# A change to a kernel

A Trainium2 kernel in Tile for eight cores. Each change is traced through the code before it is run; then its result is given, and at the end why.

## The inputs

From the reference program:

~~~python
kernel_name = 'mk_xattn_ffn_d1_seqx_r4_57e658'
~~~

The reference program's inputs, by name, type and shape, before any split over the cores:

~~~text
x: bfloat16 [4, 512, 256]
ctx_1024: bfloat16 [4, 1601, 256]
L0_xattn_Wq: bfloat16 [256, 256]
L0_xattn_bq: bfloat16 [256]
L0_xattn_Wk: bfloat16 [256, 256]
L0_xattn_bk: bfloat16 [256]
L0_xattn_Wv: bfloat16 [256, 256]
L0_xattn_bv: bfloat16 [256]
L0_xattn_Wo: bfloat16 [256, 256]
L0_xattn_bo: bfloat16 [256]
L0_ffn_gate_w: bfloat16 [8, 256]
L0_ffn_w_up: bfloat16 [8, 768, 256]
L0_ffn_w_down: bfloat16 [8, 256, 384]
L0_ffn_sg_gate: bfloat16 [384, 256]
L0_ffn_sg_up: bfloat16 [384, 256]
L0_ffn_sg_down: bfloat16 [256, 384]
~~~

## The kernel

This version passes the check below.

~~~python
from concourse import bass, mybir
from concourse.masks import make_identity
F32 = mybir.dt.float32
BF = mybir.dt.bfloat16
I32 = mybir.dt.int32
ACTF = mybir.ActivationFunctionType
ALU = mybir.AluOpType
def input_shard_spec():
    b = ("core_a", "core_b")
    return {"x": (b, None, None), "ctx_1024": (b, None, None)}
def kernel(tc, ins, outs):
    nc = tc.nc
    out = outs[0]
    x_d = ins["x"]
    ctx_d = ins["ctx_1024"]
    import contextlib
    with contextlib.ExitStack() as st:
        cst = st.enter_context(tc.sbuf_pool(name="cst", bufs=1))
        wk = st.enter_context(tc.sbuf_pool(name="wk", bufs=2))
        hp = st.enter_context(tc.sbuf_pool(name="hp", bufs=3))
        po = st.enter_context(tc.psum_pool(name="po", bufs=1))
        pa = contextlib.ExitStack()
        ps = pa.enter_context(tc.psum_pool(name="ps", bufs=3))
        ET = mybir.EngineType
        startup = contextlib.ExitStack()
        startup.enter_context(tc.manual_schedule(engines={ET.Pool, ET.PE, ET.DVE, ET.Activation}))
        warm = cst.tile([128, 512], BF, name="warm")
        nc.vector.memset(warm[:], 0.0)
        par_v = nc.vector.snap(nc.vector.partition_id() & 1)
        xa = cst.tile([128, 2, 2, 256], BF, name="xa")
        nc.sync.dma_start(out=xa[:], in_=x_d[0].rearrange("(t p two) d -> p t two d", t=2, p=128, two=2))
        ctxT = cst.tile([128, 2, 512], BF, name="ctxT")
        wnat = {}
        def load_w(n, eng):
            t = cst.tile([128, 2, 256], BF, name="nat" + n)
            eng.dma_start(out=t[:], in_=ins["L0_xattn_" + n].rearrange("(c p) d -> p c d", p=128))
            wnat[n] = t
        load_w("Wk", nc.sync)
        load_w("Wq", nc.sync)
        load_w("Wv", nc.sync)
        nc.sync.dma_start_transpose(out=ctxT[:], in_=ctx_d[0, 0:512, :])
        bqkv = cst.tile([128, 3, 2], BF, name="bqkv")
        bo_bc = cst.tile([128, 256], BF, name="bo_bc")
        gate_n = cst.tile([8, 256], BF, name="gate_n")
        WoT = cst.tile([128, 2, 256], BF, name="WoT")
        nc.sync.dma_start_transpose(out=WoT[:], in_=ins["L0_xattn_Wo"][:, :])
        nc.sync.dma_start(out=bo_bc[:], in_=ins["L0_xattn_bo"][None, :].to_broadcast([128, 256]))
        nc.sync.dma_start(out=gate_n[:], in_=ins["L0_ffn_gate_w"][:, :])
        def load_b(i, n):
            nc.gpsimd.dma_start(out=bqkv[:, i, :], in_=ins["L0_xattn_" + n].rearrange("(c p) -> p c", p=128))
        acw = cst.tile([128, 1], F32, name="acw")
        nc.vector.memset(acw[:], 0.0)
        nc.scalar.activation(out=acw[:], in_=acw[:], func=ACTF.Exp)
        hm = cst.tile([128, 8], F32, name="hm")
        nc.gpsimd.memset(hm[:], 1.0)
        nc.gpsimd.affine_select(out=hm[:], in_=hm[:], compare_op=ALU.is_ge, fill=0.0, base=0,
                                pattern=[[-16, 8]], channel_multiplier=1)
        nc.gpsimd.affine_select(out=hm[:], in_=hm[:], compare_op=ALU.is_ge, fill=0.0, base=15,
                                pattern=[[16, 8]], channel_multiplier=-1)
        hmB = cst.tile([128, 8, 128], BF, name="hmB")
        nc.vector.tensor_copy(out=hmB[:], in_=hm[:].unsqueeze(2).to_broadcast([128, 8, 128]))
        ident = cst.tile([128, 128], BF, name="ident")
        make_identity(nc, ident[:])
        mhalf = cst.tile([128, 2], F32, name="mhalf")
        nc.gpsimd.memset(mhalf[:], -0.5)
        load_b(0, "bk")
        load_b(1, "bq")
        M01 = cst.tile([128, 2, 64], BF, name="M01")
        nc.gpsimd.memset(M01[:], 1.0)
        nc.gpsimd.affine_select(out=M01[:], in_=M01[:], compare_op=ALU.is_ge, fill=0.0, base=0,
                                pattern=[[1, 2], [2, 64]], channel_multiplier=-1)
        PT = [cst.tile([128, 16, 256], BF, name="PT0"), cst.tile([128, 16, 512], BF, name="PT1")]
        V1 = cst.tile([128, 4, 16, 17], BF, name="V1")
        nc.vector.memset(V1[:, :, :, 16:17], 1.0)
        wg, wu, wd = [], [], []
        guT = cst.tile([128, 2, 384], BF, name="sgT")
        uuT = cst.tile([128, 2, 384], BF, name="suT")
        ddT = cst.tile([128, 3, 256], BF, name="sdT")
        nc.sync.dma_start_transpose(out=guT[:], in_=ins["L0_ffn_sg_gate"][:, :])
        nc.sync.dma_start_transpose(out=uuT[:], in_=ins["L0_ffn_sg_up"][:, :])
        nc.sync.dma_start_transpose(out=ddT[:], in_=ins["L0_ffn_sg_down"][:, :])
        wg.append(guT[:, :, :]); wu.append(uuT[:, :, :]); wd.append(ddT[:, :, :])
        upv = ins["L0_ffn_w_up"].rearrange("e r d -> (e r) d")
        dnv = ins["L0_ffn_w_down"].rearrange("e r d -> (e r) d")
        for e in range(0, 8, 2):
            upT = cst.tile([128, 2, 1536], BF, name=f"upT{e}")
            dnT = cst.tile([128, 3, 512], BF, name=f"dnT{e}")
            nc.sync.dma_start_transpose(out=upT[:], in_=upv[e * 768:(e + 2) * 768, :])
            nc.sync.dma_start_transpose(out=dnT[:], in_=dnv[e * 256:(e + 2) * 256, :])
            for k in range(2):
                wg.append(upT[:, :, k * 768:k * 768 + 384])
                wu.append(upT[:, :, k * 768 + 384:k * 768 + 768])
                wd.append(dnT[:, :, k * 256:(k + 1) * 256])
        def layernorm(src, dst, tag):
            mv = wk.tile([128, 2], F32, name="mv", tag="mv" + tag)
            st6 = wk.tile([128, 6], F32, name="st", tag="st" + tag)
            nc.vector.bn_stats(out=st6[:], in_=src)
            yield
            nc.vector.bn_aggr(out=mv[:], in_=st6[:])
            ve = wk.tile([128, 1], F32, name="ve", tag="ve" + tag)
            nc.vector.tensor_scalar(out=ve[:], in0=mv[:, 1:2], scalar1=1e-5, scalar2=None, op0=ALU.add)
            rstd = wk.tile([128, 1], F32, name="rstd", tag="rs" + tag)
            nc.gpsimd.tensor_tensor(out=rstd[:], in0=ve[:], in1=mhalf[:, 0:1], op=ALU.pow)
            yield
            nc.vector.tensor_scalar(out=dst, in0=src, scalar1=mv[:, 0:1], scalar2=rstd[:],
                                    op0=ALU.subtract, op1=ALU.mult)
            yield
        pw = ps.tile([128, 512], F32, name="pw", tag="s")
        def fill(n):
            for _ in range(n):
                nc.tensor.matmul(pw[:], warm[:, 0:128], warm[:], start=True, stop=True)
        WT = {"Wo": WoT}
        def wtrans(n, eng):
            p = ps.tile([128, 2, 256], BF, name="ptr", tag="s")
            for c in range(2):
                for o in range(2):
                    nc.tensor.transpose(p[:, c, o * 128:(o + 1) * 128], wnat[n][:, o, c * 128:(c + 1) * 128], ident[:])
            t = cst.tile([128, 2, 256], BF, name="T" + n)
            if eng is nc.scalar:
                nc.scalar.copy(out=t[:], in_=p[:])
            else:
                nc.vector.tensor_copy(out=t[:], in_=p[:])
            WT[n] = t
        KT = cst.tile([128, 2, 512], BF, name="KT")
        QTs = cst.tile([128, 2, 2, 128], BF, name="QTs")
        QTm = cst.tile([128, 2, 2, 8, 128], BF, name="QTm")
        b32 = cst.tile([128, 2, 2], F32, name="b32")
        def kproj(o):
            p = ps.tile([128, 512], F32, name="pk", tag="s")
            for c in range(2):
                nc.tensor.matmul(p[:], WT["Wk"][:, c, o * 128:(o + 1) * 128], ctxT[:, c, :], start=c == 0, stop=c == 1)
            nc.scalar.activation(out=KT[:, o, :], in_=p[:], func=ACTF.Identity, bias=b32[:, 0, o:o + 1])
        v_t = {}
        def vevac(kt2, eng):
            (eng.copy if eng is nc.scalar else eng.tensor_copy)(
                out=V1[:, 2 * kt2:2 * kt2 + 2, :, 0:16], in_=v_t[kt2][:].rearrange("p k (h d) -> p k h d", h=16))
        def vproj(kt2):
            p = (po if kt2 else ps).tile([128, 2, 256], F32, name="pv", tag="m" if kt2 else "s")
            for k in range(2):
                kt = kt2 * 2 + k
                for c in range(2):
                    nc.tensor.matmul(p[:, k, :], ctxT[:, c, kt * 128:(kt + 1) * 128], WT["Wv"][:, c, :], start=c == 0, stop=c == 1)
            v_t[kt2] = p
        xn = cst.tile([128, 2, 256], BF, name="xn")
        xnT = cst.tile([128, 2, 2, 128], BF, name="xnT")
        xsel = [xa[:, t, bass.ds(par_v, 1), :][:, 0, :] for t in range(2)]
        pq = [None, None]
        def xtrans(t):
            p = (po if t else ps).tile([128, 2, 128], BF, name="pxt", tag="m" if t else "s")
            for c in range(2):
                nc.tensor.transpose(p[:, c, :], xn[:, t, c * 128:(c + 1) * 128], ident[:])
            nc.vector.tensor_copy(out=xnT[:, t, :, :], in_=p[:])
        def qproj(t):
            pq[t] = (po if t else ps).tile([128, 2, 128], F32, name="pq", tag="m" if t else "s")
            for o in range(2):
                for c in range(2):
                    nc.tensor.matmul(pq[t][:, o, :], WT["Wq"][:, c, o * 128:(o + 1) * 128], xnT[:, t, c, :], start=c == 0, stop=c == 1)
        def qs(t, o):
            nc.vector.tensor_scalar(out=QTs[:, t, o, :], in0=pq[t][:, o, :], scalar1=b32[:, 1, o:o + 1], scalar2=0.25,
                                    op0=ALU.add, op1=ALU.mult)
        def qm(t, o, m0):
            nc.vector.tensor_tensor(out=QTm[:, t, o, m0:m0 + 4, :], in0=QTs[:, t, o, None, :].to_broadcast([128, 4, 128]),
                                    in1=hmB[:, m0:m0 + 4, :], op=ALU.mult)
        fill(4)
        pw = ps.tile([128, 512], F32, name="pw2", tag="s")
        fill(2)
        ln0 = layernorm(xsel[0], xn[:, 0, :], "a0")
        ln1 = layernorm(xsel[1], xn[:, 1, :], "a1")
        next(ln0)
        next(ln0)
        load_b(2, "bv")
        wtrans("Wk", nc.vector)
        wtrans("Wq", nc.scalar)
        next(ln0)
        next(ln1)
        wtrans("Wv", nc.scalar)
        xtrans(0)
        next(ln1)
        nc.vector.tensor_copy(out=b32[:], in_=bqkv[:, 0:2, :])
        kproj(0)
        qproj(0)
        qs(0, 0)
        qs(0, 1)
        qm(0, 0, 0)
        kproj(1)
        nc.gpsimd.memset(PT[0][:, :, 0:64], 0.0)
        par_p = nc.gpsimd.snap(nc.gpsimd.partition_id() & 1)
        bvT = cst.tile([128, 2, 128], BF, name="bvT")
        nc.gpsimd.tensor_copy(out=bvT[:], in_=bqkv[:, 2, :].unsqueeze(2).to_broadcast([128, 2, 128]))
        nc.gpsimd.memset(PT[1][:, :, 0:64], 0.0)
        xb = cst.tile([128, 2, 256], F32, name="xb")
        for t in range(2):
            nc.gpsimd.tensor_tensor(out=xb[:, t, :], in0=xa[:, t, bass.ds(par_p, 1), :][:, 0, :], in1=bo_bc[:], op=ALU.add)
        o_ps = [None, None]
        s_t = {}
        def korder(t):
            return [1, 0] if t == 0 else [3, 2, 0, 1]
        def heads(t, i):
            return slice(4 * i, 4 * i + 4) if t == 0 else slice(2 * i, 2 * i + 2)
        def scores(t, i):
            s = ps.tile([128, 2, 512], F32, name="s", tag="s")
            s_t[t, i] = s
            for n, kt in enumerate(korder(t)):
                lo = 64 if n == 0 else 0
                c0, c1 = max(0, 128 * n - 64), 128 * n + 64
                for g in range(2):
                    h = (4 * i + 2 * g) if t == 0 else 2 * i + g
                    c, m = h // 8, h % 8
                    lhs = KT[:, c, kt * 128:(kt + 1) * 128]
                    if t == 0:
                        nc.tensor.matmul(s[:, g, 0:384].rearrange("p (h q) -> p h q", h=2)[:, :, c0:c1], lhs,
                                         QTm[:, 0, c, m:m + 2, lo:128], start=True, stop=True)
                    else:
                        nc.tensor.matmul(s[:, g, c0:c1], lhs, QTm[:, 1, c, m, lo:128], start=True, stop=True)
        def soft(t, i):
            s = s_t.pop((t, i))
            P = PT[t][:, heads(t, i), :]
            if t == 0:
                nc.scalar.activation(out=P[:, :, 64:256].rearrange("p (g h) q -> p g h q", g=2),
                                     in_=s[:, :, 0:384].rearrange("p g (h q) -> p g h q", h=2), func=ACTF.Exp)
            else:
                nc.scalar.activation(out=P[:, :, 64:512], in_=s[:, :, 0:448], func=ACTF.Exp)
            D = P[:, :, 64:192].rearrange("p h (b q) -> p h b q", b=2)
            (nc.gpsimd if t else nc.vector).tensor_tensor(out=D, in0=D, in1=M[:, None, None, :].to_broadcast([128, 4 - 2 * t, 2, 64]),
                                                          op=ALU.mult)
        def pv(t, i):
            ko = korder(t)
            for h in range(16)[heads(t, i)]:
                for n, kt in enumerate(ko):
                    nc.tensor.matmul(o_ps[t][:, h, :], PT[t][:, h, 128 * n:128 * n + 128], V1[:, kt, h, :],
                                     start=n == 0, stop=n == len(ko) - 1)
        x1 = [None, None]
        xT = [None, None]
        xh = [None, None]
        xs = [None, None]
        gT = cst.tile([128, 2, 8], BF, name="gT")
        def gate_trans():
            p = po.tile([128, 2, 8], BF, name="pg", tag="m")
            for c in range(2):
                nc.tensor.transpose(p[:, c, :], gate_n[:, c * 128:(c + 1) * 128], ident[0:8, 0:8])
            nc.vector.tensor_scalar(out=gT[:], in0=p[:], scalar1=-1.0, scalar2=None, op0=ALU.mult)
        safe = cst.tile([128, 2], BF, name="safe")
        def post(t, On=None):
            if On is None:
                o = o_ps[t]
                r = wk.tile([128, 16], F32, name="r", tag=f"r{t}")
                nc.vector.reciprocal(out=r[:], in_=o[:, :, 16])
                yield "r"
                On = wk.tile([128, 16, 16], BF, name="On", tag=f"On{t}")
                nc.vector.tensor_tensor(out=On[:], in0=o[:, :, 0:16], in1=r[:].unsqueeze(2).to_broadcast([128, 16, 16]), op=ALU.mult)
                ge = wk.tile([128, 16], F32, name="ge", tag=f"ge{t}")
                nc.vector.tensor_scalar(out=ge[:], in0=r[:], scalar1=1e-25, scalar2=None, op0=ALU.is_ge)
                nc.vector.scalar_tensor_tensor(out=ge[:], in0=r[:], scalar=1e25, in1=ge[:], op0=ALU.is_le, op1=ALU.mult,
                                               accum_out=safe[:, t:t + 1])
                yield "On"
            p = po.tile([128, 2, 128], BF, name="pOT", tag="m")
            Of = On[:].rearrange("p h d -> p (h d)")
            for c in range(2):
                nc.tensor.transpose(p[:, c, :], Of[:, c * 128:(c + 1) * 128], ident[:])
            OT = wk.tile([128, 2, 128], BF, name="OT", tag=f"OT{t}")
            nc.vector.tensor_copy(out=OT[:], in_=p[:])
            yield "OT"
            p = po.tile([128, 256], F32, name="pwo", tag="m")
            for c in range(2):
                nc.tensor.matmul(p[:], bvT[:, c, :], WT["Wo"][:, c, :], start=c == 0, stop=False)
            for c in range(2):
                nc.tensor.matmul(p[:], OT[:, c, :], WT["Wo"][:, c, :], start=False, stop=c == 1)
            x1[t] = cst.tile([128, 256], F32, name=f"x1_{t}")
            nc.vector.tensor_tensor(out=x1[t][:], in0=p[:], in1=xb[:, t, :], op=ALU.add)
            yield "x1"
            x2 = cst.tile([128, 256], BF, name=f"x2_{t}")
            ln = layernorm(x1[t][:], x2[:], f"b{t}")
            next(ln)
            yield "bn"
            next(ln)
            yield "aggr"
            next(ln)
            yield "x2"
            p = po.tile([128, 2, 128], BF, name="px2", tag="m")
            for c in range(2):
                nc.tensor.transpose(p[:, c, :], x2[:, c * 128:(c + 1) * 128], ident[:])
            xT[t] = cst.tile([128, 2, 128], BF, name=f"xT{t}")
            xh[t] = cst.tile([128, 2, 128], BF, name=f"xh{t}")
            nc.vector.tensor_copy(out=xT[t][:], in_=p[:])
            yield "xT"
            nc.vector.tensor_scalar(out=xh[t][:], in0=xT[t][:], scalar1=0.5, scalar2=None, op0=ALU.mult)
            yield "xh"
            p = po.tile([128, 8], F32, name="plg", tag="m")
            for c in range(2):
                nc.tensor.matmul(p[:], xT[t][:, c, :], gT[:, c, :], start=c == 0, stop=c == 1)
            mx = wk.tile([128, 8], F32, name="mx", tag=f"mx{t}")
            nc.vector.max(out=mx[:], in_=p[:])
            ex = wk.tile([128, 8], F32, name="ex", tag=f"ex{t}")
            nc.scalar.activation(out=ex[:], in_=p[:], func=ACTF.Exp, bias=mx[:, 7:8], scale=-1.0)
            yield "max"
            em = wk.tile([128, 8], F32, name="em", tag=f"em{t}")
            sm = wk.tile([128, 1], F32, name="sm", tag=f"sm{t}")
            nc.vector.scalar_tensor_tensor(out=em[:], in0=p[:], scalar=mx[:, 6:7], in1=ex[:], op0=ALU.is_le, op1=ALU.mult,
                                           accum_out=sm[:])
            rs = wk.tile([128, 1], F32, name="rsm", tag=f"rsm{t}")
            nc.vector.reciprocal(out=rs[:], in_=sm[:])
            yield "em"
            comb = wk.tile([128, 8], F32, name="comb", tag=f"cb{t}")
            nc.vector.tensor_scalar(out=comb[:], in0=em[:], scalar1=rs[:], scalar2=0.5, op0=ALU.mult, op1=ALU.mult)
            yield "comb"
            D = wk.tile([128, 8, 128], BF, name="D", tag=f"D{t}")
            xs[t] = cst.tile([128, 2, 8, 128], BF, name=f"xs{t}")
            for q in range(2):
                for e in range(4 * q, 4 * q + 4):
                    nc.vector.tensor_scalar(out=D[:, e, :], in0=ident[:], scalar1=comb[:, e:e + 1], scalar2=None, op0=ALU.mult)
                yield "D"
                for c in range(2):
                    p = pf.tile([128, 512], F32, name="pxs", tag="gu")
                    nc.tensor.matmul(p[:], x2[:, c * 128:(c + 1) * 128],
                                     D[:, 4 * q:4 * q + 4, :].rearrange("p e q -> p (e q)"), start=True, stop=True)
                    ov = xs[t][:, c, 4 * q:4 * q + 4, :].rearrange("p e q -> p (e q)")
                    if c == 1 or t == 0:
                        nc.vector.tensor_copy(out=ov, in_=p[:])
                    else:
                        nc.scalar.copy(out=ov, in_=p[:])
                yield "xs"
        y_all = cst.tile([128, 2, 256], BF, name="y_all")
        y_ps = [None, None]
        h_t = {}
        g_t = {}
        def gu(t, e):
            ss = [pf.tile([128, 512], F32, name="ff", tag="gu") for b in range(2)]
            for b, (w, rhs) in enumerate(((wg[e], xT[t][:]), (wu[e], xh[t][:] if e == 0 else xs[t][:, :, e - 1, :]))):
                for h in range(3):
                    for c in range(2):
                        nc.tensor.matmul(ss[b][:, h * 128:(h + 1) * 128], w[:, c, h * 128:(h + 1) * 128], rhs[:, c, :],
                                         start=c == 0, stop=c == 1)
            th = hp.tile([128, 384], BF, name="th", tag="th")
            nc.scalar.activation(out=th[:], in_=ss[0][:, 0:384], func=ACTF.Tanh, scale=0.5)
            ub = hp.tile([128, 384], BF, name="ub", tag="ub")
            nc.scalar.copy(out=ub[:], in_=ss[1][:, 0:384])
            g_t[t, e] = ss[0], th, ub
        def glu1(t, e):
            g, th, ub = g_t.pop((t, e))
            a = hp.tile([128, 384], BF, name="a", tag="a")
            nc.vector.scalar_tensor_tensor(out=a[:], in0=th[:], scalar=1.0, in1=g[:, 0:384], op0=ALU.add, op1=ALU.mult)
            g_t[t, e] = a, ub
        def glu2(t, e):
            a, ub = g_t.pop((t, e))
            hh = hp.tile([128, 384], BF, name="hh", tag="hh")
            nc.vector.tensor_tensor(out=hh[:], in0=a[:], in1=ub[:], op=ALU.mult)
            h_t[t, e] = hh
        def down(t, e):
            if e == 0:
                y_ps[t] = po.tile([128, 256], F32, name="y", tag="oy")
            hh = h_t.pop((t, e))
            for h in range(3):
                nc.tensor.matmul(y_ps[t][:], hh[:, h * 128:(h + 1) * 128], wd[e][:, h, :],
                                 start=e == 0 and h == 0, stop=e == 8 and h == 2)
            if e == 8:
                nc.vector.tensor_tensor(out=y_all[:, t, :], in0=y_ps[t][:], in1=x1[t][:], op=ALU.add)
        ones = cst.tile([128, 2], BF, name="ones")
        nc.gpsimd.memset(ones[:], 1.0)
        def count_safe():
            p = po.tile([1, 2], F32, name="pcnt", tag="m")
            nc.tensor.matmul(p[:], ones[:, 0:1], safe[:], start=True, stop=True)
            n_safe = cst.tile([1, 1], I32, name="n_safe")
            with nc.allow_low_precision("counts"):
                nc.vector.reduce_sum(out=n_safe[:], in_=p[:], axis=mybir.AxisListType.X)
            return nc.values_load(n_safe[0:1, 0:1], engines=[ET.PE, ET.DVE, ET.Activation, ET.Pool], min_val=0, max_val=6000)
        def exact_attention(t):
            nk = 256 * (t + 1)
            am = cst.tile([128, 2, 512], F32, name="am")
            nc.gpsimd.memset(am[:], 0.0)
            nc.gpsimd.affine_select(out=am[:], in_=am[:], compare_op=ALU.is_ge, fill=-3e38, base=256 * t,
                                    pattern=[[1, 2], [-1, 512]], channel_multiplier=2)
            On = wk.tile([128, 16, 16], BF, name="On", tag=f"On{t}")
            for h in range(16):
                c, m = h // 8, h % 8
                p = pf.tile([128, 512], F32, name="es", tag="gu")
                nc.tensor.matmul(p[:, 0:nk], QTm[:, t, c, m, :], KT[:, c, 0:nk], start=True, stop=True)
                sm = wk.tile([128, 512], F32, name="sm_", tag="esm")
                nc.vector.tensor_tensor(out=sm[:, 0:nk], in0=p[:, 0:nk], in1=am[:, bass.ds(par_v, 1), 0:nk][:, 0, :], op=ALU.add)
                mx = wk.tile([128, 2], F32, name="emx", tag="emx")
                nc.vector.reduce_max(out=mx[:, 0:1], in_=sm[:, 0:nk], axis=mybir.AxisListType.X)
                nc.vector.tensor_scalar(out=mx[:, 1:2], in0=mx[:, 0:1], scalar1=-1.0, scalar2=None, op0=ALU.mult)
                P = wk.tile([128, 512], BF, name="eP", tag="eP")
                rs = wk.tile([128, 2], F32, name="ers", tag="ers")
                nc.scalar.activation(out=P[:, 0:nk], in_=sm[:, 0:nk], func=ACTF.Exp, bias=mx[:, 1:2], accum_out=rs[:, 0:1])
                p = pf.tile([128, 512], BF, name="ept", tag="gu")
                for kt in range(nk // 128):
                    nc.tensor.transpose(p[:, kt * 128:(kt + 1) * 128], P[:, kt * 128:(kt + 1) * 128], ident[:])
                eT = wk.tile([128, 512], BF, name="eT", tag="eT")
                nc.vector.tensor_copy(out=eT[:, 0:nk], in_=p[:, 0:nk])
                p = pf.tile([128, 16], F32, name="eo", tag="gu")
                for kt in range(nk // 128):
                    nc.tensor.matmul(p[:], eT[:, kt * 128:(kt + 1) * 128], V1[:, kt, h, 0:16], start=kt == 0, stop=kt == nk // 128 - 1)
                nc.vector.reciprocal(out=rs[:, 1:2], in_=rs[:, 0:1])
                nc.vector.tensor_scalar(out=On[:, h, :], in0=p[:], scalar1=rs[:, 1:2], scalar2=None, op0=ALU.mult)
            return On
        def step(g):
            if g is not None:
                next(g, None)
        steps = [(0, i) for i in range(4)] + [(1, i) for i in range(8)]
        N = len(steps)
        posts = [None, None]
        def upto(g, *names):
            for name in names:
                while next(g) != name:
                    pass
        def upto(g, *names):
            for name in names:
                while next(g) != name:
                    pass
        scores(0, 0)
        next(ln1)
        qm(0, 0, 4)
        scores(0, 1)
        vproj(0)
        qm(0, 1, 0)
        xtrans(1)
        scores(0, 2)
        M = cst.tile([128, 64], BF, name="M")
        nc.vector.tensor_copy(out=M[:], in_=M01[:, bass.ds(par_v, 1), :])
        units = [(t, e) for t in range(2) for e in range(9)]
        o_ps[0] = po.tile([128, 16, 17], F32, name="o0", tag="oy")
        for n, (t, i) in enumerate(steps):
            early, late = {4: (None, "On"), 5: ("OT", "x1"), 6: ("bn", "aggr"), 7: ("x2", "xT"), 8: ("xh", "max"),
                           9: ("comb", "D"), 10: ("xs", "D"), 11: ("xs", None)}.get(n, (None, None))
            if n < N - 3:
                soft(t, i)
            if n == 0:
                qm(0, 1, 4)
                qproj(1)
                vevac(0, nc.scalar)
                scores(*steps[3])
                qs(1, 0)
                qs(1, 1)
                qm(1, 0, 0)
            elif n + 3 < N:
                if early:
                    upto(posts[0], early)
                scores(*steps[n + 3])
            elif early:
                upto(posts[0], early)
            if n == 1:
                qm(1, 0, 4)
                vproj(1)
            if n == 2:
                gate_trans()
            if n == 4:
                vevac(1, nc.scalar)
            if n in (3, 4):
                qm(1, 1, 4 * (n - 3))
            if n == N - 4:
                for k in range(N - 3, N):
                    soft(*steps[k])
                pa.close()
                pf = st.enter_context(tc.psum_pool(name="pf", bufs=6, reuse_waits="tile"))
            if n == N - 3:
                gu(*units[0])
            k = n - 1 if n < 5 else n - 2
            if k >= 0 and n != 5:
                if steps[k] == (1, 0):
                    o_ps[1] = po.tile([128, 16, 17], F32, name="o1", tag="oy")
                pv(*steps[k])
            if n == 4:
                posts[0] = post(0)
            if late:
                upto(posts[0], late)
        glu1(*units[0])
        pv(*steps[N - 2])
        gu(*units[1])
        pv(*steps[N - 1])
        posts[1] = post(1)
        upto(posts[1], "On")
        glu1(*units[1])
        glu2(*units[0])
        plan = (("OT", "x1"), ("bn", "aggr"), ("x2", None), ("xT", "xh"), ("max", None), ("em", "comb"), ("D", None), ("xs", "D"), ("xs", None))
        U = len(units)
        for n in range(U):
            A, B = plan[n] if n < len(plan) else (None, None)
            if n + 2 < U:
                gu(*units[n + 2])
                glu1(*units[n + 2])
            if A:
                upto(posts[1], A)
            down(*units[n])
            if n + 1 < U:
                glu2(*units[n + 1])
            if B:
                upto(posts[1], B)
            if n == 12:
                n_ok = count_safe()
        with tc.If(n_ok < 5096, preferred_fallthrough_block=False):
            for t in range(2):
                for _ in post(t, exact_attention(t)):
                    pass
                for e in range(9):
                    gu(t, e)
                    glu1(t, e)
                    glu2(t, e)
                    down(t, e)
        st.enter_context(startup)
        every = cst.tile([128, 8, 512], BF, name="every")
        with tc.collective(replica_groups=[list(range(8))], shared_outs=[every[:]], sems=1) as cc:
            (recv,) = cc.sems
            inc = cc.remote_dma_broadcast_einops(every[:], y_all[:].rearrange("p t d -> p (t d)"), remote_sem=recv,
                                                 repeat="R p f -> S p R f")
            cc.wait_inc(recv, inc, acquire=[every[:]])
        for r in range(8):
            ov = out[r // 2].rearrange("(t p two) d -> two p t d", t=2, p=128, two=2)
            nc.sync.dma_start(out=ov[r % 2], in_=every[:, r, :].rearrange("p (t d) -> p t d", t=2))
~~~

## The check

Each version is built for the chip and then run in the instruction-level simulator with its race detector on. The run must end, and the outputs must be finite and agree with the reference within bounds. A version can fail by a data race, a semaphore race, a deadlock, NaN or inf, wrong values, a read of memory that it has not written, or a refusal by the build. The simulator fills memory that was never written with NaN and refuses most reads of bytes that still belong to an earlier tile. Tile gives a tile its slot at its first write; tiles of one tag take their slots in the order in which the code first writes them, while other ready work may be reordered; a deadlock over slots is found when the kernel is built.

## Change 1, to the kernel above

~~~diff
--- before.py
+++ after.py
@@ -229,10 +229,10 @@
                 for n, kt in enumerate(ko):
                     nc.tensor.matmul(o_ps[t][:, h, :], PT[t][:, h, 128 * n:128 * n + 128], V1[:, kt, h, :],
                                      start=n == 0, stop=n == len(ko) - 1)
-        x1 = [None, None]
-        xT = [None, None]
-        xh = [None, None]
-        xs = [None, None]
+        x1 = [cst.tile([128, 256], F32, name=f"x1_{t}") for t in range(2)]
+        xT = [cst.tile([128, 2, 128], BF, name=f"xT{t}") for t in range(2)]
+        xh = [cst.tile([128, 2, 128], BF, name=f"xh{t}") for t in range(2)]
+        xs = [cst.tile([128, 2, 8, 128], BF, name=f"xs{t}") for t in range(2)]
         gT = cst.tile([128, 2, 8], BF, name="gT")
         def gate_trans():
             p = po.tile([128, 2, 8], BF, name="pg", tag="m")
@@ -265,10 +265,9 @@
                 nc.tensor.matmul(p[:], bvT[:, c, :], WT["Wo"][:, c, :], start=c == 0, stop=False)
             for c in range(2):
                 nc.tensor.matmul(p[:], OT[:, c, :], WT["Wo"][:, c, :], start=False, stop=c == 1)
-            x1[t] = cst.tile([128, 256], F32, name=f"x1_{t}")
             nc.vector.tensor_tensor(out=x1[t][:], in0=p[:], in1=xb[:, t, :], op=ALU.add)
             yield "x1"
-            x2 = cst.tile([128, 256], BF, name=f"x2_{t}")
+            x2 = wk.tile([128, 256], BF, name="x2", tag=f"x2_{t}")
             ln = layernorm(x1[t][:], x2[:], f"b{t}")
             next(ln)
             yield "bn"
@@ -279,8 +278,6 @@
             p = po.tile([128, 2, 128], BF, name="px2", tag="m")
             for c in range(2):
                 nc.tensor.transpose(p[:, c, :], x2[:, c * 128:(c + 1) * 128], ident[:])
-            xT[t] = cst.tile([128, 2, 128], BF, name=f"xT{t}")
-            xh[t] = cst.tile([128, 2, 128], BF, name=f"xh{t}")
             nc.vector.tensor_copy(out=xT[t][:], in_=p[:])
             yield "xT"
             nc.vector.tensor_scalar(out=xh[t][:], in0=xT[t][:], scalar1=0.5, scalar2=None, op0=ALU.mult)
@@ -304,7 +301,6 @@
             nc.vector.tensor_scalar(out=comb[:], in0=em[:], scalar1=rs[:], scalar2=0.5, op0=ALU.mult, op1=ALU.mult)
             yield "comb"
             D = wk.tile([128, 8, 128], BF, name="D", tag=f"D{t}")
-            xs[t] = cst.tile([128, 2, 8, 128], BF, name=f"xs{t}")
             for q in range(2):
                 for e in range(4 * q, 4 * q + 4):
                     nc.vector.tensor_scalar(out=D[:, e, :], in0=ident[:], scalar1=comb[:, e:e + 1], scalar2=None, op0=ALU.mult)
@@ -319,7 +315,8 @@
                     else:
                         nc.scalar.copy(out=ov, in_=p[:])
                 yield "xs"
-        y_all = cst.tile([128, 2, 256], BF, name="y_all")
+        y_all = [cst.tile([128, 256], BF, name=f"y{t}") for t in range(2)]
+        every = [cst.tile([128, 8, 256], BF, name=f"every{t}") for t in range(2)]
         y_ps = [None, None]
         h_t = {}
         g_t = {}
@@ -353,7 +350,7 @@
                 nc.tensor.matmul(y_ps[t][:], hh[:, h * 128:(h + 1) * 128], wd[e][:, h, :],
                                  start=e == 0 and h == 0, stop=e == 8 and h == 2)
             if e == 8:
-                nc.vector.tensor_tensor(out=y_all[:, t, :], in0=y_ps[t][:], in1=x1[t][:], op=ALU.add)
+                nc.vector.tensor_tensor(out=y_all[t][:], in0=y_ps[t][:], in1=x1[t][:], op=ALU.add)
         ones = cst.tile([128, 2], BF, name="ones")
         nc.gpsimd.memset(ones[:], 1.0)
         def count_safe():
@@ -362,7 +359,7 @@
             n_safe = cst.tile([1, 1], I32, name="n_safe")
             with nc.allow_low_precision("counts"):
                 nc.vector.reduce_sum(out=n_safe[:], in_=p[:], axis=mybir.AxisListType.X)
-            return nc.values_load(n_safe[0:1, 0:1], engines=[ET.PE, ET.DVE, ET.Activation, ET.Pool], min_val=0, max_val=6000)
+            return n_safe
         def exact_attention(t):
             nk = 256 * (t + 1)
             am = cst.tile([128, 2, 512], F32, name="am")
@@ -393,6 +390,33 @@
                 nc.vector.reciprocal(out=rs[:, 1:2], in_=rs[:, 0:1])
                 nc.vector.tensor_scalar(out=On[:, h, :], in0=p[:], scalar1=rs[:, 1:2], scalar2=None, op0=ALU.mult)
             return On
+        def fallback(n_ok, flying):
+            with tc.If(n_ok < 5096, preferred_fallthrough_block=False):
+                for t in range(2):
+                    for _ in post(t, exact_attention(t)):
+                        pass
+                for e in range(9):
+                    gu(0, e)
+                    glu1(0, e)
+                    glu2(0, e)
+                    down(0, e)
+                for u in flying:
+                    gu(*u)
+                    glu1(*u)
+                    if len(flying[u]) == 1:
+                        glu2(*u)
+                        new = [h_t.pop(u)]
+                    else:
+                        new = g_t.pop(u)
+                    for o, n in zip(flying[u], new):
+                        nc.vector.tensor_copy(out=o[:], in_=n[:])
+        def send(t):
+            with tc.collective(replica_groups=[list(range(8))], shared_outs=[every[t][:]], sems=1) as cc:
+                (recv,) = cc.sems
+                inc = cc.remote_dma_broadcast_einops(every[t][:], y_all[t][:], remote_sem=recv, repeat="R p f -> S p R f")
+                cc.wait_inc(recv, inc, acquire=[every[t][:]])
+            nc.sync.dma_start(out=out[:, 256 * t:256 * t + 256, :].rearrange("b (p two) d -> p b (two d)", two=2),
+                              in_=every[t][:].rearrange("p (b two) d -> p b (two d)", two=2))
         def step(g):
             if g is not None:
                 next(g, None)
@@ -485,24 +509,17 @@
                 glu2(*units[n + 1])
             if B:
                 upto(posts[1], B)
-            if n == 12:
-                n_ok = count_safe()
-        with tc.If(n_ok < 5096, preferred_fallthrough_block=False):
-            for t in range(2):
-                for _ in post(t, exact_attention(t)):
-                    pass
-                for e in range(9):
-                    gu(t, e)
-                    glu1(t, e)
-                    glu2(t, e)
-                    down(t, e)
+            if n == 5:
+                n_safe = count_safe()
+            if n == 7:
+                n_ok = nc.values_load(n_safe[0:1, 0:1], engines=[ET.PE, ET.DVE, ET.Activation, ET.Pool], min_val=0, max_val=6000)
+            if n == 8:
+                flying = {u: [h_t[u]] for u in list(h_t)}
+                flying.update({u: list(g_t[u]) for u in list(g_t)})
+                saved = dict(h_t), dict(g_t)
+                fallback(n_ok, flying)
+                h_t.update(saved[0])
+                g_t.update(saved[1])
+                send(0)
         st.enter_context(startup)
-        every = cst.tile([128, 8, 512], BF, name="every")
-        with tc.collective(replica_groups=[list(range(8))], shared_outs=[every[:]], sems=1) as cc:
-            (recv,) = cc.sems
-            inc = cc.remote_dma_broadcast_einops(every[:], y_all[:].rearrange("p t d -> p (t d)"), remote_sem=recv,
-                                                 repeat="R p f -> S p R f")
-            cc.wait_inc(recv, inc, acquire=[every[:]])
-        for r in range(8):
-            ov = out[r // 2].rearrange("(t p two) d -> two p t d", t=2, p=128, two=2)
-            nc.sync.dma_start(out=ov[r % 2], in_=every[:, r, :].rearrange("p (t d) -> p t d", t=2))
+        send(1)
~~~

### Trace

1. Hunks in order.
- `x1`, `xT`, `xh`, `xs` become `cst` tiles made once per t. `post` no longer makes them.
- `x2` moves to `wk`, tag `x2_{t}`, two slots.
- `y_all` and `every` become two tiles each: `[128,256]` and `[128,8,256]` BF.
- `down` writes `y_all[t][:]`.
- `count_safe` returns the tile. `values_load` moves to n == 7 and the count to n == 5.
- `fallback` is new: an `If` that redoes t=0 whole and the units in flight.
- `send` is new: one collective and one output DMA per t, with t=0 sent at n == 8 and t=1 at the end.

2. Does the branch run? `safe` is a `[128,2]` count over 16 heads, at most 16·128·2 = 4096 in total. `n_ok < 5096` therefore holds, and the fallback is taken on every core, both before and after the change. Its contents decide the result.

3. Is the count complete at n == 5? `safe[:, 1:2]` is written before the yield "On", and `upto(posts[1], "On")` runs before the `plan` loop; `safe[:, 0:1]` is written earlier. At n=5 the plan gives ("em", "comb"), so `plg`, the last `po` tag "m" tile of `post`, has had its last read in `em`. `pcnt` can take that one slot. Everything after "comb" in `post` uses `pf`. `n_safe` is loaded at n=7 on PE, DVE, Activation and Pool, which are the engines used inside the branch.

4. Which units are in flight at n == 8? At n=7: `gu(1,0)`, `glu1(1,0)`, `down(0,7)`, `glu2(0,8)`. At n=8: `gu(1,1)`, `glu1(1,1)`, A="xs", `down(0,8)`, `glu2(1,0)`. So `h_t = {(1,0): hh}` and `g_t = {(1,1): (a, ub)}`. `flying` holds lists of length 1 and 2. No `g_t` entry still names a PSUM tile, because `glu1` replaced `(ss[0], th, ub)`.

5. Does the original pass finish its `post(1)` before the branch? Plan entries 7 and 8 consume "xs", "D", "xs", so both halves of `xs[1]` are written. `gu(1,1)` at n=8 reads `xs[1][:, :, 0, :]`, which the first "xs" (n=7) wrote. The generator is left at its final yield with no instructions after it.

6. The fallback by hand. Both `post(t, exact_attention(t))` calls rewrite `x1[t]`, `xT[t]`, `xh[t]`, `xs[t]` in the same tiles that the code after the branch reads, which is what the hoisting serves. Units (0,0) to (0,8) follow, and `down(0,8)` rewrites `y_all[0]`. Then (1,0): `gu`, `glu1`, length 1, so `glu2`, `h_t.pop`, copy of the new `hh` into the old `hh`. Then (1,1): length 2, so `g_t.pop` gives `(a, ub)`, copied in that same order. Shapes are all `[128,384]` BF. `saved` restores both dicts afterwards, with the original tile objects. At n=9, `glu2(1,1)` and `down(1,0)` read the refreshed bytes.

7. Could y of t=1 already hold an old contribution? `down(1,0)` is first called at n=9, with `start` true at e==0 and h==0, so the PSUM group of t=1 opens after the branch. In the branch, `y_ps[0]` is a new tile of tag "oy". The earlier one had its last read in `down(0,8)` at n=8, and the branch's own is read in its `down(0,8)`. The single slot passes on in order, to `y_ps[1]` last.

8. Do slots of `hp` deadlock across the branch? With three slots per tag, `hh(1,0)`, `a(1,1)` and `ub(1,1)` stay live to n=9, so each of those tags has two slots for the branch. Branch units run strictly one after another: each `a` and `ub` ends at `glu2`, each `hh` at `down` or at the copy. `th` has no live holder. One slot would suffice. The suspicion is a strict rotation: `hh(1,0)` is tile 9 of its tag, and the third branch tile would be number 12, the same residue mod 3, held until after the branch. Slot allocation is described as taking from a free pool, not from a fixed rotation, so two free slots serve. A build-time deadlock is a residual risk only if the allocator rotates.

9. PSUM in the branch: `pf` has six slots and none is live at entry, since `gu(1,1)`'s pair was read by `glu1` and the copy to `ub`. Each unit takes two `ff` tiles, each half of `post` two `pxs`, and each head an `es`/`ept`/`eo` sequence, and the readers of each are written before the next unit, half or head, so the slots come free again. That closes.

10. `x2` in `wk`: the t=0 and t=1 tags each see two tiles, the second in the branch, with two slots. Growth is 1 KiB; `every` and `y_all` keep their total bytes. A sum of the large tiles stays near 150 KiB, below the roughly 208 KiB the Trainium skill's SBUF page gives.

11. WAR across the branch: the fallback writes `xs[1]` and `xT[1]` after `gu(1,0)` and `gu(1,1)` read them on PE. They are the same tile objects, so access tracking sees the pair. The copy into the old `hh` follows its `glu2` write on DVE and precedes `down(1,0)` on PE, again one tile.

12. The early send. `send(0)` reads `y_all[0]`, last written in the branch, and nothing writes it afterwards. `down(1,8)` writes `y_all[1]`, a separate tile, so a remote read in flight has no overlapping writer. `every[0]` and `every[1]` are separate, each filled by one collective and read by the output DMA after `cc.wait_inc(..., acquire=[every[t][:]])`. Each collective takes its own `cc.sems`. Whether two collectives share a hardware semaphore is not printed, so no fault can be rested on that.

13. Does a wait in the first send block work that a peer needs? Every core sends t=0 before it needs t=1, and all run the same order. If the wait sits on Pool, units 9 to 17 use PE, DVE and Activation only, so they proceed. The output DMA on `nc.sync` waits for data that every peer sends without depending on this core's output. No cycle.

14. Remote writes beside transposing DMAs: the Trainium skill's page on debugging hangs warns of a DMA hang when they are in flight together. All `dma_start_transpose` calls fill weights or `ctxT` (`dnT6` the last), and unit (0,7), whose `down` reads `dnT6`'s second half, precedes `send(0)`. The transposes on SP have landed by then on that core.

15. Output indices. The old mapping: core r, row `256t + 2p + r%2` of batch `r//2`. The new destination: `out[:, 256t:256t+256, :]` as `p b (two d)`, row 256t+2p+two. The source has r = 2b+two, with (two d) 512 contiguous elements on both sides. For r=5, t=1, p=3: b=2, two=1, row 263; the old form also gives 263. Partition stays dim 0 in SBUF, and the dtype stays BF as before.

16. Weighing. No certain fault was found. The riskiest new access is the branch's `tensor_copy(out=o[:], in_=n[:])` into tiles held over the branch; it closes on `saved` and the restore plus the two spare `hp` slots. The remaining doubts are the slot policy of step 8 (deadlock) and semaphore handling over two collectives. The forecast is a pass.

Verdict before the run: it passes the check (chance of passing: 74 in 100).

### Result

The version passed the check.

## Why change 1 passed

A near version deadlocked:

~~~text
concourse.bass_interp.DeadlockException: Deadlock detected!
Tile pcnt_809 (needed by I-810, InstMatmult from kernel.py::358) is waiting for a slot of tag 'm' of pool 'po' (bufs=1); all of that tag's slots are held by plg_797.
If the tiles on a line above must be live at the same time, raise bufs= for their tag or give some of them another tag.
Core 0, ins I-812, InstTensorReduce from kernel.py::361 deadlocked waiting for instruction I-810, InstMatmult from kernel.py::358 to complete in instruction I-812
Core 0, ins I-815, InstMatmult from kernel.py::328 deadlocked waiting for instruction I-810, InstMatmult from kernel.py::358 to start in instruction I-815
[cut]
~~~

From that version to this one:

~~~diff
--- before.py
+++ after.py
@@ -510,7 +510,7 @@
             if B:
                 upto(posts[1], B)
-            if n == 4:
+            if n == 5:
                 n_safe = count_safe()
-            if n == 6:
+            if n == 7:
                 n_ok = nc.values_load(n_safe[0:1, 0:1], engines=[ET.PE, ET.DVE, ET.Activation, ET.Pool], min_val=0, max_val=6000)
             if n == 8:
~~~

The place that could most easily have broken is the call of `count_safe()` inside the `plan` loop. Its tile `pcnt` uses tag "m" of `po`, which has one slot. That slot is held by `plg`, whose last reader is the `em` instruction, `in0=p[:], scalar=mx[:, 6:7]`, issued between the yields "max" and "em".

Plan entry 4 is ("max", None) and entry 5 is ("em", "comb"). With `if n == 5:`, `upto(posts[1], "em")` and "comb" have run, so `plg` has no reader left. `post` after "comb" takes its PSUM tiles from `pf` alone.

The near version called it at n == 4, after "max" but before `em` was written. Its message says `pcnt_809` waits for a slot of tag 'm' held by `plg_797`, and I-812, the reduce in `count_safe`, waits for the matmul I-810. The likely rest of the cycle: under `manual_schedule` DVE keeps the written order, so `em`, which would free `plg`, stands behind I-812. The move to n == 5 removes that. The rule comes from the code (one slot, written order) and the message.

The unchanged kernel was protected by `if n == 12:`, far past `em`. The move of `values_load` from 6 to 7 was not run by itself.

On a chip. No chip run of this version is shown, and a pass in the simulator leaves that open.

The trace in hindsight. Step 3 decided it: at n=5 `plg` "has had its last read in `em`", which is what the near version lacked. Step 14 is false in "unit (0,7), whose `down` reads `dnT6`'s second half": `wd[0]` is the shared expert, so `wd[7]` is the first half and `wd[8]` the second. `down(0,8)` also precedes `send(0)`, so its closing stands. Step 13's Pool wait is not made by `cc.wait_inc` itself: by default `cc.wait_inc` executes nothing, and later accesses of the acquired `every[t]` wait. Step 8 is false in "each `a` and `ub` ends at `glu2`" for the branch's unit (1,1): that unit skips `glu2`, and its `a` and `ub` end at the copy into the saved tiles; its slot count stands. Step 8 leaned on an unprinted slot policy; the pass settles that no slot deadlock arose, and settles step 12's semaphore doubt for the simulator only. Step 16 ranked the branch copies above the count as riskiest; the near version's message points at the count.

To carry over. When a tile from a one-slot PSUM tag is requested between the steps of a generator, check that the last reader of the tag's previous tile has already been written, above all where the schedule is manual.
